# A change to a kernel

A Trainium2 kernel in raw Bass. Each change is traced through the code before it is run; then its result is given, and at the end why.

## The inputs

From the reference program:

~~~python
kernel_name = 'mk_flamingo_gated_d1_seqx_r8_3654a6'
~~~

The reference program's inputs, by name, type and shape:

~~~text
x: float32 [8, 128, 256]
ctx_2048: float32 [8, 128, 256]
g_xattn: float32 [1]
g_ffn: float32 [1]
L0_xattn_w: float32 [256]
L0_xattn_u: float32 [256]
L0_ffn_SU_ug: float32 [256]
L0_ffn_SU_dp: float32 [1024]
L0_ffn_Wscale_ug: float32 [2048]
L0_ffn_Wscale_dp: float32 [256]
L0_ffn_W_up: float32 [1024, 256]
L0_ffn_W_gate: float32 [1024, 256]
L0_ffn_W_down: float32 [256, 1024]
~~~

## The kernel

This version passes the check below. Parts that the changes do not touch are left out, as marked.

~~~python
from contextlib import ExitStack
import concourse.bass as bass
from concourse import mybir
F32 = mybir.dt.float32
F32R = mybir.dt.float32r
ALU = mybir.AluOpType
ACT = mybir.ActivationFunctionType
P = 128
NB = 8
C = 256
INTER = 1024
CT = C // P
JT = INTER // P
GB = 2
NG = NB // GB
GT = GB * P
LAST = NG - 1
PASSES = (((0,), range(JT)), ((1,), range(5)), ((1, 2), range(5, JT)), ((3, 2), range(5)), ((3,), range(5, JT)))
ROWS = [(chunks, j) for chunks, js in PASSES for j in js]
SLOTS = len(ROWS)
HOME = (3, 1, 2, 0)
EPS = 1e-5
C_MAX, C_MIN = 56.0, -50.0
M_NEG, M_POS = 0.45, 0.05
SCALE_DP = INTER ** -0.5
V_W, V_U, V_SUG, V_SDP, V_SUP, V_SGATE, V_WDP, V_GATE = 0, 2, 4, 6, 14, 22, 30, 32
NV = 34
WARM = GT
NBANKS = 4
WHOLE = ()
HELD = (0, 1)
RING = 4
NM = JT // 2
PE_STAGES = {
    -1: [("warm", 9), ("keys", 0), ("warm", 5), ("center", 0), ("w", 0), ("warm", 2), ("x_part", 0), ("w", 1), ("w_rest", 0), ("keys", 1), ("w", 2),
        ("w_rest", 1), ("w", 3), ("y_part", 0), ("w_rest", 2), ("ones", 0), ("w_rest", 3), ("m", 0), ("warm_ug", 2), ("keys", 2)],
# ... lines 37 to 41 left out
    10: [("ones", 2)],
    13: [("fwht", 3)],
    14: [("ones", 3)],
}
ACT_STAGES = {
    -1: [("setup", 0), ("own", 0), ("decay", 0), ("keys", 0), ("ratio", 0), ("signs", 0), ("ve1", 1), ("norm1", 1), ("center", 0), ("recip", 0), ("w_hi", 0),
        ("w_hi", 1), ("w_lo", 0), ("w_hi", 2), ("w_lo", 1), ("w_hi", 3), ("keys", 1), ("ve1", 2), ("square", 0), ("ve1", 3), ("w_hi", 4), ("rstd2", 0),
        ("norm1", 2), ("f_hi", 0), ("m_hi", 0), ("w_lo", 2), ("recip", 1), ("w_lo", 3), ("w_hi", 5), ("keys", 2)],
# ... lines 50 to 55 left out
    10: [("exp_block", (("rstd2", 2), ("recip", 3)))],
    11: [("f_hi", 2)],
    13: [("x_hi", 3), ("square", 3)],
    14: [("exp_block", (("rstd2", 3),)), ("f_hi", 3)],
}
DVE_STAGES = {
    -1: [("stats1", 0), ("setup_rows", 0), ("norm1", 0), ("setup_shift", 0), ("stats1", 1), ("outs", 0), ("scan_a", 0), ("mix_den", 0),
        ("av", 0), ("scan_av", 0), ("mix_num", 0), ("estimate", 0), ("newton", 0), ("stats1", 2), ("stats1", 3),
        ("scan_a", 1), ("root", 0), ("f_scaled", 0), ("mix_den", 1), ("f_lo", 0), ("m_lo", 0), ("av", 1), ("scan_av", 1), ("mix_num", 1),
# ... lines 65 to 74 left out
    10: [("root", 2), ("f_scaled", 2), ("f_lo", 2), ("estimate", 3)],
    11: [("newton", 3), ("x1", 3)],
    12: [("out", 0)],
    13: [("x_lo", 3)],
    14: [("root", 3), ("f_scaled", 3), ("f_lo", 3)],
    18: [("out", 1)],
    22: [("out", 2)],
}
POOL_STAGES = {
    -1: [("rstd1", 0), ("rstd1", 1), ("fly", 0), ("fly", 1), ("fly", 2), ("error", 0), ("fly", 3), ("fly", 6), ("rstd1", 2), ("fly", 4), ("rstd1", 3),
        ("fly", 5), ("fly", 7), ("w_lo", 4), ("error", 1), ("w_lo", 5), ("av", 2), ("norm1", 3)],
# ... lines 86 to 91 left out
    9: [("error", 3)],
    12: [("sum", 3)],
}
DOWNS = {
    6: [0], 7: [1], 8: [2], 9: [3], 10: [4], 11: [5], 12: [6, 7], 13: [8, 9], 14: [10, 11], 15: [12], 16: [13], 17: [14], 18: [15], 19: [16],
    20: [17], 21: [18, 19], 22: [20],
}
def stages(table):
    return [part for q in range(-1, SLOTS) for item in table.get(q, []) for part in (item[1] if item[0] == "exp_block" else (item,))]
def places(table, name):
    return [g for n, g in stages(table) if n == name]
def width(q):
    return GT * len(ROWS[q][0])
def first(q, g):
    return g in ROWS[q][0] and not any(g in ROWS[r][0] for r in range(q))
def final(q, g):
    return g in ROWS[q][0] and not any(g in ROWS[r][0] for r in range(q + 1, SLOTS))
UNITS = []
for q in range(SLOTS):
    n = width(q) // GT
    u = UNITS[-1][-1] + 1 if UNITS else 0
    u += u % n
    UNITS.append(range(u, u + n))
FILLS = []
# ... lines 116 to 119 left out
INDEX = {item: n for n, item in enumerate(FILLS)}
HALVES = [item for item in FILLS if item[0] in ("gate", "up")]
FILLED = {item: n + 1 for n, item in enumerate(HALVES)}
W_HI, M_HI = (places(ACT_STAGES, n) for n in ("w_hi", "m_hi"))
W_FULL, W_REST = (places(PE_STAGES, n) for n in ("w", "w_rest"))
X_HI = places(ACT_STAGES, "x_hi")
M_FULL = places(PE_STAGES, "m")
SHARED = ("norm1", "av", "error", "w_lo", "m_lo", "fly", "x_lo")
ON_DVE = {n: places(DVE_STAGES, n) for n in SHARED}
ON_POOL = {n: places(POOL_STAGES, n) for n in SHARED}
ON_ACT = {n: places(ACT_STAGES, n) for n in SHARED}
def build(nc, x, xt, ct, rows, consts, weights, w_down, out):
    with ExitStack() as stack:
        def sb(name, shape, dt=F32):
            return stack.enter_context(nc.sbuf_tensor(name, shape, dt))
        def bank(name):
            return stack.enter_context(nc.psum_tensor(name, [P, 512], F32))
        def sem(name):
            return stack.enter_context(nc.semaphore(name))
        X = sb("X", [P, NB, C])
        XT = sb("XT", [P, NG, CT, GT])
        V = sb("V", [P, NG, CT, GB, P])
        VR = sb("VR", [1, C])
        HI = sb("HI", [P, 3 * P + NV])
        STEP = sb("STEP", [P, GT])
        STEPR = sb("STEPR", [P, GT], F32R)
        WPLUS = sb("WPLUS", [P, C], F32R)
        TG = sb("TG", [P, 2])
        DEC, SUMU, CUR, RATIO, MPOS, NEGM, OUTS = (sb(n, [P, CT]) for n in ("DEC", "SUMU", "CUR", "RATIO", "MPOS", "NEGM", "OUTS"))
        NHALF = sb("NHALF", [P, GB])
        EPSC = sb("EPSC", [P, 1])
        ONES = sb("ONES", [P, P])
        MEAN, OWN = (sb(n, [P, P], F32R) for n in ("MEAN", "OWN"))
        GG = sb("GG", [P, CT, CT, P], F32R)
        AT = sb("AT", [P, CT, CT, P], F32R)
        D0 = sb("D0", [P, CT, GB, P])
        ALPHA = sb("ALPHA", [P, JT])
        WN = sb("WN", [P, 2, JT, C])
        WTH = sb("WTH", [P, 2, JT, CT, P], F32R)
        WTL = sb("WTL", [P, 2, JT, CT, P], F32R)
        DN = sb("DN", [P, JT, C])
        NI = sb("NI", [P, P], F32R)
        DB = sb("DB", [P, JT, C])
        MH = sb("MH", [P, JT, C], F32R)
        ML = sb("ML", [P, JT, C], F32R)
# ... lines 165 to 167 left out
        EA = sb("EA", [P, NG - len(HELD), CT, GB, P])
        SQ = sb("SQ", [P, CT * GT + 1])
        SP_ = sb("SP_", [P, CT * GT + 1])
        YT = sb("YT", [P, CT, GT])
        DEN, R0 = (sb(n, [P, 2, CT, GB, P]) for n in ("DEN", "R0"))
        XH = sb("XH", [P, CT, GT], F32R)
        XL = sb("XL", [P, CT, GT], F32R)
        FSQ = sb("FSQ", [P, CT, GT])
        FSUM = sb("FSUM", [P, GT])
        RR, RB = (sb(n, [P, GT]) for n in ("RR", "RB"))
        FN = sb("FN", [P, CT, GT])
        FH = sb("FH", [P, NG, CT, GT], F32R)
        FL = sb("FL", [P, NG, CT, GT], F32R)
        S = sb("S", [P, RING * GT])
        H = sb("H", [P, RING * GT])
        HH = sb("HH", [P, JT, 2 * GT], F32R)
        HL = sb("HL", [P, JT, 2 * GT], F32R)
        UG = [bank(f"UG{i}") for i in range(NBANKS)]
        OD = bank("OD")
        KZ = bank("KZ")
        FX = bank("FX")
        VB = bank("VB")
        HAD, NEG, IDENT, VT = HI[:, 0:P], HI[:, P:2 * P], HI[:, 2 * P:3 * P], HI[:, 3 * P:3 * P + NV]
# ... lines 191 to 193 left out
        const_in, row_in, down_in, stored = (sem(n) for n in ("const_in", "row_in", "down_in", "stored"))
# ... lines 195 to 201 left out
        filled, m_full, m_hi, w_full, w_hi, w_left, ni_ready = (sem(n) for n in (
            "filled", "m_full", "m_hi", "w_full", "w_hi", "w_left", "ni_ready"))
        by_dve, by_pool, by_act = ({n: sem(f"{n}_{e}") for n in SHARED} for e in ("dve", "pool", "act"))
        stats1, mv1, ve1, nm1, rstd1, shifted, k_turned, a_ready = (sem(n) for n in (
            "stats1", "mv1", "ve1", "nm1", "rstd1", "shifted", "k_turned", "a_ready"))
        scanned_a, scanned_v, den_ready, av_ready, num_ready = (sem(n) for n in ("scanned_a", "scanned_v", "den_ready", "av_ready", "num_ready"))
        ln_ready, r0_ready, y0_ready, y_ready, y_first = (sem(n) for n in ("ln_ready", "r0_ready", "y0_ready", "y_ready", "y_first"))
        x1_first, x1_ready, x_hi, f_full, squared, summed, v_full, log_ready, rr_ready = (sem(n) for n in (
            "x1_first", "x1_ready", "x_hi", "f_full", "squared", "summed", "v_full", "log_ready", "rr_ready"))
        e_ready, f_scaled, f_hi, f_lo = (sem(n) for n in ("e_ready", "f_scaled", "f_hi", "f_lo"))
        silu_ready, h_ready, h_hi, h_lo, down_full, out_ready, emptied = (sem(n) for n in (
            "silu_ready", "h_ready", "h_hi", "h_lo", "down_full", "out_ready", "emptied"))
        def arrival(g):
            return min(g, 2)
        def total(g, t):
            if g == 0:
                return OD[:, t * GT:(t + 1) * GT]
            side = int(g == 2)
            return (KZ, OD)[t][:, side * GT:(side + 1) * GT]
        def totals(q, t):
            if len(ROWS[q][0]) == 1:
                return total(ROWS[q][0][0], t)
            return (KZ, OD)[t][:, :]
        def homes(q):
            at = [HOME[g] for g in ROWS[q][0]]
            return slice(at[0], at[-1] + 1, at[1] - at[0]) if len(at) > 1 else slice(at[0], at[0] + 1)
        def fill(item):
            if item[0] == "m":
                return (KZ, KZ, VB, OD)[M_FULL.index(item[1])]
            return UG[INDEX[item] % NBANKS]
        def ring(tile, q):
            u = UNITS[q][0] % RING
            return tile[:, u * GT:u * GT + width(q)]
        def before(q):
            return max([r for r in range(q) for u in UNITS[r] if u + RING in UNITS[q]], default=-1)
        def gate_part(q):
            return fill(("up", q))[:, 0:GT] if width(q) == GT else fill(("gate", q))[:, :]
        def up_part(q):
            return fill(("up", q))[:, GT:2 * GT] if width(q) == GT else fill(("up", q))[:, :]
        def wait_bank_free(eng, item):
            if item[0] == "m":
                k = M_FULL.index(item[1])
                if k == 0:
                    eng.wait_ge(a_ready, 2)
                elif k == 1:
                    wait_shared(eng, "m_lo", M_FULL[0])
                elif k == 2:
                    eng.wait_ge(a_ready, 3)
                else:
                    eng.wait_ge(x1_ready, 1)
                return
            n = INDEX[item] - NBANKS
            if n >= 0:
                kind, k = FILLS[n]
                if kind == "up":
                    eng.wait_ge(h_ready, k + 1)
                elif kind == "gate":
                    eng.wait_ge(silu_ready, k + 1)
                else:
                    wait_shared(eng, kind + "_lo", k)
        def wait_shared(eng, name, *items):
            for on, done in ((ON_DVE, by_dve), (ON_POOL, by_pool), (ON_ACT, by_act)):
                counts = [on[name].index(n) + 1 for n in items if n in on[name]]
                if counts:
                    eng.wait_ge(done[name], max(counts))
        def w_part(tile, n):
            m, j = n % 2, 2 * (n // 2)
            return tile[:, m, j:j + 2, :, :].rearrange("p j t q -> p (j t q)")
        def n_part(n):
            return WN[:, n % 2, 2 * (n // 2):2 * (n // 2) + 2, :].rearrange("p j c -> p (j c)")
        def m_part(tile, a):
            return tile[:, 2 * a:2 * a + 2, :].rearrange("p j c -> p (j c)")
        def exps(g):
            if g in HELD:
                return OD[:, :].rearrange("p (t b q) -> p t b q", t=CT, b=GB)
            return EA[:, g - len(HELD), :, :, :]
        def values(g):
            if g in HELD:
                return OD[:, :].rearrange("p (t b q) -> p t b q", t=CT, b=GB)
            return V[:, g, :, :, :]
        def states(tile):
            return tile[:, 0:CT * GT].rearrange("p (t b q) -> p t b q", t=CT, b=GB)
        def lanes(tile):
            return tile.rearrange("p t b q -> p (t b) q")
        def normalise(eng, g, done):
            eng.wait_ge(rstd1, g + 1)
            for b in range(GB):
                n = GB * g + b
                i = eng.tensor_scalar(X[:, n, :], X[:, n, :], MV1[:, n, 0:1], RS1[:, n:n + 1], ALU.subtract, ALU.mult)
            i.then_inc(done, 1)
        def multiply_values(eng, g, done):
            eng.wait_ge(ctx_in[arrival(g)], 16)
            if g in HELD:
                eng.wait_ge(den_ready, g + 1)
            else:
                eng.wait_ge(a_ready, g + 1)
            eng.tensor_tensor(lanes(values(g)), lanes(exps(g)), lanes(V[:, g, :, :, :]), ALU.mult).then_inc(done, 1)
        def reciprocal_error(eng, g, done):
            eng.wait_ge(r0_ready, g + 1)
            eng.tensor_tensor(lanes(DEN[:, g % 2, :, :, :]), lanes(DEN[:, g % 2, :, :, :]), lanes(R0[:, g % 2, :, :, :]), ALU.mult).then_inc(done, 1)
        def split_weight(eng, n, done):
            eng.wait_ge(w_hi, W_HI.index(n) + 1)
            src = fill(("w", n))[:, :] if n in W_FULL else n_part(n)
            eng.tensor_tensor(w_part(WTL, n), src, w_part(WTH, n).bitcast(F32), ALU.subtract).then_inc(done, 1)
        def split_x1(eng, g, done):
            eng.wait_ge(x_hi, X_HI.index(g) + 1)
            if X_HI.index(g):
                eng.wait_ge(f_full, g)
            eng.tensor_tensor(XL[:, :, :], XT[:, g, :, :], XH[:, :, :].bitcast(F32), ALU.subtract).then_inc(done, 1)
        def fly(eng, n, done):
            level, h, sign = n // 4, n // 2 % 2, n % 2
            half = slice(h * JT // 2, (h + 1) * JT // 2)
            if level:
                wait_shared(eng, "fly", 2 * h, 2 * h + 1)
                s, d = (a[:, half, :].rearrange("p (two r) c -> p two (r c)", two=2) for a in (DB, DN))
                eng.tensor_tensor(d[:, sign, :], s[:, 0, :], s[:, 1, :], ALU.subtract if sign else ALU.add).then_inc(done, 1)
            else:
                eng.wait_ge(down_in, 16)
                s, d = (a[:, half, :].rearrange("p (i two) c -> p i two c", two=2) for a in (DN, DB))
                eng.tensor_tensor(d[:, :, sign, :], s[:, :, 0, :], s[:, :, 1, :], ALU.subtract if sign else ALU.add).then_inc(done, 1)
        block = stack.enter_context(nc.Block())
        @block.sync
        def _(sp):
            def load_x(i):
                b = slice(GB * i, GB * (i + 1) if i < 2 else NB)
                sp.dma_start(X[:, b, :], x[:, b, :]).then_inc(x_in[i], 16)
            def load_xt(i):
                g = slice(i, i + 1 if i < 2 else NG)
                sp.dma_start(XT[:, g, :, :], xt[:, g, :, :]).then_inc(xt_in[i], 16)
            def load_ctx(i):
                g = slice(i, i + 1 if i < 2 else NG)
                sp.dma_start(V[:, g, :, :, :], ct[:, g, :, :, :]).then_inc(ctx_in[i], 16)
            def load_w(m, h):
                j = slice(h * JT // 2, (h + 1) * JT // 2)
                sp.dma_start(WN[:, m, j, :], weights[:, m, j, :]).then_inc(w_in[m, h], 16)
            load_x(0)
            sp.dma_start(VR[:, :], rows).then_inc(row_in, 16)
            sp.dma_start(HI[:, :], consts).then_inc(const_in, 16)
            load_x(1)
            load_ctx(0)
            sp.dma_start(DN[:, :, :], w_down).then_inc(down_in, 16)
            load_w(0, 0)
            load_xt(0)
            load_w(1, 0)
            load_x(2)
            load_w(0, 1)
            load_w(1, 1)
            load_ctx(1)
            load_xt(1)
            load_ctx(2)
            load_xt(2)
            for g in range(LAST):
                sp.wait_ge(out_ready, CT * (g + 1))
                sp.dma_start(out[:, g, :, :], XT[:, g, :, :]).then_inc(stored, 16)
            for t in range(CT):
                sp.wait_ge(out_ready, CT * LAST + t + 1)
                sp.dma_start(out[:, LAST, t, :], XT[:, LAST, t, :]).then_inc(stored, 16)
            sp.wait_ge(stored, 16 * (LAST + CT))
        @block.gpsimd
        def _(pool):
            pool.memset(ONES[:, :], 1.0 / C).then_inc(ones_set, 1)
            pool.memset(WPLUS[:, :].bitcast(F32), 0.0).then_inc(plus_clear, 1)
            pool.iota(STEP[:, :].rearrange("p (b q) -> p b q", b=GB), [[0, GB], [-1, P]], 0, 0, allow_small_or_imprecise_dtypes=True).then_inc(steps_set, 1)
            pool.wait_ge(steps_set, 1)
            pool.tensor_copy(STEPR[:, :], STEP[:, :]).then_inc(steps_r, 1)
            pool.memset(D0[:, :, :, :], 0.0).then_inc(d_clear, 1)
            pool.memset(NHALF[:, :], -0.5).then_inc(half, 1)
            pool.memset(MEAN[:, :].bitcast(F32), -1.0 / C).then_inc(ones_set, 1)
            pool.memset(SQ[:, 0:1], 0.0).then_inc(pads, 1)
            pool.memset(SP_[:, 0:1], 0.0).then_inc(pads, 1)
            pool.memset(EPSC[:, :], EPS * C).then_inc(eps_set, 1)
            def stage(name, g):
                if name == "rstd1":
                    pool.wait_ge(half, 1)
                    pool.wait_ge(ve1, g + 1)
                    pool.tensor_tensor(RS1[:, GB * g:GB * (g + 1)], VE1[:, GB * g:GB * (g + 1)], NHALF[:, :], ALU.pow).then_inc(rstd1, 1)
                elif name == "fly":
                    fly(pool, g, by_pool["fly"])
                elif name == "x1_first":
                    pool.wait_ge(f_full, 1)
                    pool.tensor_tensor(XT[:, 0, :, :], XT[:, 0, :, :], YT[:, :, :], ALU.add).then_inc(x1_first, 1)
                elif name == "norm1":
                    normalise(pool, g, by_pool["norm1"])
                elif name == "w_lo":
                    split_weight(pool, g, by_pool["w_lo"])
                elif name == "av":
                    multiply_values(pool, g, by_pool["av"])
                elif name == "error":
                    reciprocal_error(pool, g, by_pool["error"])
                elif name == "x_lo":
                    split_x1(pool, g, by_pool["x_lo"])
                elif name == "sum":
                    pool.wait_ge(squared, CT + g)
                    if g > 2:
                        pool.wait_ge(v_full, g)
                    pool.tensor_tensor(FSUM[:, :], FSQ[:, 0, :], FSQ[:, 1, :], ALU.add).then_inc(summed, 1)
            for q in range(-1, SLOTS):
                if q >= 0:
                    n = width(q)
                    pool.wait_ge(h_hi, q + 1)
                    pool.tensor_tensor(HL[:, q % JT, 0:n], ring(H, q), HH[:, q % JT, 0:n].bitcast(F32), ALU.subtract).then_inc(h_lo, 1)
                for name, g in POOL_STAGES.get(q, []):
                    stage(name, g)
        @block.scalar
        def _(act):
            def stage(name, g):
# ... lines 408 to 505 left out
                elif name == "rstd2":
# ... lines 507 to 511 left out
                    if g:
                        act.wait_ge(e_ready, 3 * g)
                    act.activation(RR[:, :], RR[:, :], ACT.Exp, scale=-0.5).then_inc(rr_ready, 1)
                elif name == "f_hi":
                    for t in range(CT):
                        act.wait_ge(f_scaled, CT * g + t + 1)
                        act.activation(FH[:, HOME[g], t, :], FN[:, t, :], ACT.Copy).then_inc(f_hi, 1)
            def hi(q):
                n = width(q)
                act.wait_ge(h_ready, q + 1)
                act.activation(HH[:, q % JT, 0:n], ring(H, q), ACT.Copy).then_inc(h_hi, 1)
            def gate(q):
                j = ROWS[q][1]
                if q == 0:
                    act.preload_act_table_set("silu_and_others")
                if before(q) >= 0:
                    act.wait_ge(h_ready, before(q) + 1)
                act.wait_ge(filled, FILLED["up" if width(q) == GT else "gate", q])
                act.activation(ring(S, q), gate_part(q), ACT.Silu, scale=VT[:, V_SGATE + j:V_SGATE + j + 1]).then_inc(silu_ready, 1)
                if q:
                    hi(q - 1)
# ... lines 533 to 539 left out
        def _(dve):
            def setup_rows():
                dve.wait_ge(row_in, 16)
                dve.wait_ge(plus_clear, 1)
                dve.tensor_scalar(WPLUS[0:1, :], VR[:, :], 0.0, None, ALU.max).then_inc(wplus, 1)
                dve.wait_ge(wplus, 1)
                dve.scalar_tensor_tensor(out=WPLUS[32:33, :], in0=VR[:, :], scalar=0.0, in1=WPLUS[0:1, :].bitcast(F32),
                                         op0=ALU.max, op1=ALU.subtract).then_inc(wplus, 1)
                dve.wait_ge(const_in, 16)
                dve.tensor_scalar(DEC[:, :], VT[:, V_W:V_W + CT], 0.0, None, ALU.min).then_inc(decay_low, 1)
            def setup_shift():
                dve.wait_ge(const_in, 16)
                dve.scalar_tensor_tensor(out=SUMU[:, :], in0=VT[:, V_W:V_W + CT], scalar=0.0, in1=VT[:, V_U:V_U + CT],
                                         op0=ALU.max, op1=ALU.add).then_inc(c_ready, 1)
                dve.wait_ge(c_ready, 1)
                dve.tensor_scalar(CUR[:, :], SUMU[:, :], C_MAX, C_MIN, ALU.min, ALU.max).then_inc(c_ready, 1)
                dve.wait_ge(c_ready, 2)
                dve.tensor_scalar(MPOS[:, :], CUR[:, :], 0.0, -M_POS, ALU.max, ALU.mult).then_inc(m_ready, 1)
                dve.wait_ge(m_ready, 1)
                dve.scalar_tensor_tensor(out=NEGM[:, :], in0=CUR[:, :], scalar=-M_NEG, in1=MPOS[:, :], op0=ALU.mult, op1=ALU.add).then_inc(m_ready, 1)
            def scan(tile, g, steps, done):
                dve.tensor_tensor_scan(tile[:, 1:CT * GT + 1], D0[:, :, :, :].rearrange("p t b q -> p (t b q)"), steps,
                                       0.0, ALU.mult, ALU.add).then_inc(done, 1)
                dve.wait_ge(done, 2 * g + 1)
                dve.memset(tile[:, P:CT * GT:P], 0.0).then_inc(done, 1)
            def stage(name, g):
# ... lines 566 to 652 left out
                elif name == "root":
                    var = VB[:, 0:GT]
                    dve.wait_ge(rr_ready, g + 1)
                    dve.scalar_tensor_tensor(out=var, in0=var, scalar=EPS * C, in1=RR[:, :], op0=ALU.add, op1=ALU.mult).then_inc(e_ready, 1)
                    dve.wait_ge(e_ready, 3 * g + 1)
                    dve.tensor_tensor(var, var, RR[:, :], ALU.mult).then_inc(e_ready, 1)
                    dve.wait_ge(e_ready, 3 * g + 2)
                    dve.scalar_tensor_tensor(out=RB[:, :], in0=var, scalar=3.0, in1=RR[:, :], op0=ALU.subtract, op1=ALU.mult).then_inc(e_ready, 1)
                elif name == "f_scaled":
                    dve.wait_ge(e_ready, 3 * g + 3)
                    if g:
                        dve.wait_ge(f_hi, CT * g)
                        dve.wait_ge(f_lo, g)
                    for t in range(CT):
                        dve.scalar_tensor_tensor(out=FN[:, t, :], in0=FX[:, t * GT:(t + 1) * GT], scalar=-0.5, in1=RB[:, :],
                                                 op0=ALU.mult, op1=ALU.mult).then_inc(f_scaled, 1)
                elif name == "f_lo":
                    dve.wait_ge(f_hi, CT * (g + 1))
                    dve.tensor_tensor(FL[:, HOME[g], :, :], FN[:, :, :], FH[:, HOME[g], :, :].bitcast(F32), ALU.subtract).then_inc(f_lo, 1)
# ... lines 672 to 675 left out
                elif name == "m_lo":
                    dve.wait_ge(m_hi, M_HI.index(g) + 1)
                    dve.tensor_tensor(m_part(ML, g), fill(("m", g))[:, :], m_part(MH, g).bitcast(F32), ALU.subtract).then_inc(by_dve["m_lo"], 1)
            def out_of(g, t):
                dve.wait_ge(down_full, g + 1 if g < LAST else LAST + 1 + t)
                if g == 0:
                    dve.wait_ge(x1_first, 1)
                dve.scalar_tensor_tensor(out=XT[:, g, t, :], in0=total(g, t), scalar=OUTS[:, t:t + 1], in1=XT[:, g, t, :],
                                         op0=ALU.mult, op1=ALU.add).then_inc(out_ready, 1)
                if g == 1:
                    dve.wait_ge(out_ready, CT * g + t + 1)
                    dve.memset(total(LAST, t), 0.0).then_inc(emptied, 1)
            def hidden(q):
                j, n = ROWS[q][1], width(q)
                dve.wait_ge(silu_ready, q + 1)
                if n > GT:
                    dve.wait_ge(filled, FILLED["up", q])
                if q == 0:
                    dve.wait_ge(alpha, 1)
                    dve.wait_ge(outs, 1)
                if before(q) >= 0:
                    dve.wait_ge(h_lo, before(q) + 1)
                dve.scalar_tensor_tensor(out=ring(H, q), in0=ring(S, q), scalar=ALPHA[:, j:j + 1], in1=up_part(q),
                                         op0=ALU.mult, op1=ALU.mult).then_inc(h_ready, 1)
            for q in range(-1, SLOTS):
                if q >= 0:
                    hidden(q)
                for name, g in DVE_STAGES.get(q, []):
                    if name == "out":
                        for t in range(CT):
                            out_of(g, t)
                    else:
                        stage(name, g)
# ... lines 709 to 711 left out
        def _(pe):
            def stage(name, g):
# ... lines 714 to 781 left out
                elif name == "w_rest":
                    pe.wait_ge(w_hi, W_HI.index(g) + 1)
                    pe.wait_ge(ni_ready, 1)
                    pe.matmul(fill(("w", g))[:, :], NI[:, :], w_part(WTH, g), start=False, stop=True, skip_group_check=True).then_inc(w_left, 1)
                elif name == "fwht":
                    pe.wait_ge(f_scaled, CT * g)
# ... lines 788 to 803 left out
                elif name == "ones":
                    if g == 1:
                        pe.wait_ge(squared, CT + 1)
                        wait_shared(pe, "m_lo", M_FULL[2])
                        for t in range(CT):
                            i = pe.matmul(VB[:, 0:GT], ONES[:, :], FSQ[:, t, :], start=(t == 0), stop=(t == CT - 1))
                    elif g:
                        pe.wait_ge(e_ready, 3 * g)
# ... lines 812 to 819 left out
            def up(q):
                chunks, j = ROWS[q]
                n = width(q)
                new = max([g for g in chunks if first(q, g)], default=None)
                wait_bank_free(pe, ("up" if n == GT else "gate", q))
                fresh = q < JT and j % 2 == 0
                if fresh:
                    pe.wait_ge(w_hi, max(W_HI.index(j), W_HI.index(j + 1)) + 1)
                def product(m, w, f, t, start, stop):
                    dst = gate_part(q) if m == 0 else up_part(q)
                    return pe.matmul(dst.rearrange("p (g n) -> p g n", n=GT), w[:, m, j, t, :], f[:, homes(q), t, :],
                                     start=start, stop=stop, skip_group_check=True)
                if n == GT:
                    for t in range(CT):
                        if new is not None:
                            pe.wait_ge(f_hi, CT * new + t + 1)
                        for m in range(2):
                            product(m, WTH, FH, t, t == m == 0, False)
                    if fresh:
                        wait_shared(pe, "w_lo", j, j + 1)
                    for m in range(2):
                        for t in range(CT):
                            product(m, WTL, FH, t, False, False)
                    if new is not None:
                        pe.wait_ge(f_lo, new + 1)
                    for m in range(2):
                        for t in range(CT):
                            a = product(m, WTH, FL, t, False, t == CT - 1)
                    a.then_inc(filled, 1)
                else:
                    for m in range(2):
                        if m:
                            wait_bank_free(pe, ("up", q))
                        elif new is not None:
                            pe.wait_ge(f_hi, CT * (new + 1))
                        for w, f in ((WTH, FH), (WTL, FH), (WTH, FL)):
                            if m == 0 and f is FL and new is not None:
                                pe.wait_ge(f_lo, new + 1)
                            for t in range(CT):
                                a = product(m, w, f, t, w is WTH and f is FH and t == 0, f is FL and t == CT - 1)
                        a.then_inc(filled, 1)
            def down_part(q, t):
                chunks, j = ROWS[q]
                begins = first(q, 0) and t == 0 or first(q, 1)
                ends = [g for g in chunks if final(q, g)]
                for k, (m, h) in enumerate(((MH, HH), (ML, HH), (MH, HL))):
                    a = pe.matmul(totals(q, t), m[:, j, t * P:(t + 1) * P], h[:, q % JT, 0:width(q)],
                                  start=(begins and k == 0), stop=(bool(ends) and k == 2), skip_group_check=True)
                if ends and (t == CT - 1 or LAST in ends):
                    a.then_inc(down_full, 1)
            def down(q):
                j = ROWS[q][1]
                pe.wait_ge(h_lo, q + 1)
                if q < JT and j % 2 == 0:
                    wait_shared(pe, "m_lo", j // 2)
                for t in range(CT):
                    if first(q, 0) and t == 0:
                        wait_shared(pe, "m_lo", M_FULL[3])
                    elif first(q, 1) and t == 0:
                        pe.wait_ge(a_ready, NG)
                    elif first(q, 1):
                        pe.wait_ge(out_ready, CT)
                    elif first(q, LAST):
                        pe.wait_ge(emptied, t + 1)
                    elif final(q - 1, 2):
                        pe.wait_ge(out_ready, CT * 2 + t + 1)
                    down_part(q, t)
            for q in range(-1, SLOTS):
                if q >= 0:
                    up(q)
                for r in DOWNS.get(q, []):
                    down(r)
                for name, g in PE_STAGES.get(q, []):
                    stage(name, g)
            left = range(max(r for rs in DOWNS.values() for r in rs) + 1, SLOTS)
            for t in range(CT):
                for r in left[:-1]:
                    pe.wait_ge(h_lo, r + 1)
                    if final(r - 1, 2):
                        pe.wait_ge(out_ready, CT * 2 + t + 1)
                    down_part(r, t)
                if t == 0:
                    pe.wait_ge(h_lo, SLOTS)
                    down_part(SLOTS - 1, 0)
            down_part(SLOTS - 1, 1)
def hadamard(n):
    import numpy as np
    h = np.ones((1, 1), np.float32)
    while h.shape[0] < n:
        h = np.block([[h, h], [h, -h]])
    return h
def kernel(**inputs):
# ... lines 912 to 914 left out
    def turned(a):
        return np.ascontiguousarray(np.asarray(a).reshape(NG, GB, P, CT, P).transpose(4, 0, 3, 1, 2).reshape(P, NG, CT, GT))
# ... lines 917 to 933 left out
    args = [nc.dram_tensor(n, a.shape, F32, kind="ExternalInput").ap() for n, a in arrays.items()]
    out = nc.dram_tensor("out_0", (P, NG, CT, GT), F32, kind="ExternalOutput").ap()
# ... lines 936 to 939 left out
~~~

## The check

Each version is built for the chip and then run in the instruction-level simulator with its race detector on. The run must end, and the outputs must be finite and agree with the reference within bounds. A version can fail by a data race, a semaphore race, a deadlock, NaN or inf, wrong values, a read of memory that it has not written, or a refusal by the build. The simulator fills memory that was never written with NaN and refuses most reads of bytes that still belong to an earlier tile.

## Change 1, to the kernel above

~~~diff
--- before.py
+++ after.py
@@ -14,11 +14,9 @@
 GB = 2
 NG = NB // GB
 GT = GB * P
-LAST = NG - 1
-PASSES = (((0,), range(JT)), ((1,), range(5)), ((1, 2), range(5, JT)), ((3, 2), range(5)), ((3,), range(5, JT)))
-ROWS = [(chunks, j) for chunks, js in PASSES for j in js]
-SLOTS = len(ROWS)
-HOME = (3, 1, 2, 0)
+GROUPS = ((0,), (1,), (2,), (3,))
+LAST = len(GROUPS) - 1
+SLOTS = len(GROUPS) * JT
 EPS = 1e-5
 C_MAX, C_MIN = 56.0, -50.0
 M_NEG, M_POS = 0.45, 0.05
@@ -27,41 +25,43 @@
 NV = 34
 WARM = GT
 NBANKS = 4
+LAG = 6
+TAIL = 3
 WHOLE = ()
 HELD = (0, 1)
 RING = 4
 NM = JT // 2
 PE_STAGES = {
     -1: [("warm", 9), ("keys", 0), ("warm", 5), ("center", 0), ("w", 0), ("warm", 2), ("x_part", 0), ("w", 1), ("w_rest", 0), ("keys", 1), ("w", 2),
-        ("w_rest", 1), ("w", 3), ("y_part", 0), ("w_rest", 2), ("ones", 0), ("w_rest", 3), ("m", 0), ("warm_ug", 2), ("keys", 2)],
+        ("y_part", 0), ("w_rest", 1), ("w", 3), ("ones", 0), ("m", 0), ("w_rest", 2), ("keys", 2), ("w_rest", 3)],
     1: [("m", 1)],
     2: [("m", 2)],
     3: [("m", 3), ("fwht", 1)],
     4: [("keys", 3), ("ones", 1)],
     9: [("fwht", 2)],
-    10: [("ones", 2)],
-    13: [("fwht", 3)],
-    14: [("ones", 3)],
+    12: [("ones", 2)],
+    17: [("fwht", 3)],
+    19: [("ones", 3)],
 }
 ACT_STAGES = {
     -1: [("setup", 0), ("own", 0), ("decay", 0), ("keys", 0), ("ratio", 0), ("signs", 0), ("ve1", 1), ("norm1", 1), ("center", 0), ("recip", 0), ("w_hi", 0),
-        ("w_hi", 1), ("w_lo", 0), ("w_hi", 2), ("w_lo", 1), ("w_hi", 3), ("keys", 1), ("ve1", 2), ("square", 0), ("ve1", 3), ("w_hi", 4), ("rstd2", 0),
-        ("norm1", 2), ("f_hi", 0), ("m_hi", 0), ("w_lo", 2), ("recip", 1), ("w_lo", 3), ("w_hi", 5), ("keys", 2)],
+        ("w_hi", 1), ("w_lo", 0), ("w_hi", 2), ("keys", 1), ("ve1", 2), ("square", 0), ("w_lo", 1), ("w_hi", 3), ("ve1", 3), ("rstd2", 0),
+        ("norm1", 2), ("w_hi", 4), ("f_hi", 0), ("m_hi", 0), ("w_lo", 2), ("recip", 1), ("w_lo", 3), ("w_hi", 5), ("keys", 2)],
     1: [("m_hi", 1), ("w_hi", 6), ("x_hi", 1)],
     2: [("m_hi", 2), ("w_hi", 7)],
     3: [("m_hi", 3), ("square", 1)],
     4: [("exp_block", (("recip", 2), ("rstd2", 1), ("keys", 3))), ("f_hi", 1)],
     6: [("x_hi", 2)],
     9: [("square", 2)],
-    10: [("exp_block", (("rstd2", 2), ("recip", 3)))],
-    11: [("f_hi", 2)],
-    13: [("x_hi", 3), ("square", 3)],
-    14: [("exp_block", (("rstd2", 3),)), ("f_hi", 3)],
+    12: [("exp_block", (("rstd2", 2), ("recip", 3))), ("f_hi", 2)],
+    15: [("x_hi", 3)],
+    17: [("square", 3)],
+    19: [("exp_block", (("rstd2", 3),)), ("f_hi", 3)],
 }
 DVE_STAGES = {
     -1: [("stats1", 0), ("setup_rows", 0), ("norm1", 0), ("setup_shift", 0), ("stats1", 1), ("outs", 0), ("scan_a", 0), ("mix_den", 0),
         ("av", 0), ("scan_av", 0), ("mix_num", 0), ("estimate", 0), ("newton", 0), ("stats1", 2), ("stats1", 3),
-        ("scan_a", 1), ("root", 0), ("f_scaled", 0), ("mix_den", 1), ("f_lo", 0), ("m_lo", 0), ("av", 1), ("scan_av", 1), ("mix_num", 1),
+        ("scan_a", 1), ("mix_den", 1), ("root", 0), ("f_scaled", 0), ("f_lo", 0), ("m_lo", 0), ("av", 1), ("scan_av", 1), ("mix_num", 1),
         ("estimate", 1), ("newton", 1), ("x1", 1)],
     0: [("scan_a", 2)],
     1: [("mix_den", 2), ("x_lo", 1), ("m_lo", 1)],
@@ -72,46 +72,31 @@
     6: [("x_lo", 2), ("scan_a", 3)],
     8: [("mix_den", 3), ("scan_av", 3)],
     9: [("mix_num", 3)],
-    10: [("root", 2), ("f_scaled", 2), ("f_lo", 2), ("estimate", 3)],
-    11: [("newton", 3), ("x1", 3)],
-    12: [("out", 0)],
-    13: [("x_lo", 3)],
-    14: [("root", 3), ("f_scaled", 3), ("f_lo", 3)],
-    18: [("out", 1)],
-    22: [("out", 2)],
+    12: [("root", 2), ("f_scaled", 2), ("f_lo", 2), ("estimate", 3)],
+    13: [("newton", 3), ("x1", 3)],
+    15: [("x_lo", 3)],
+    19: [("root", 3), ("f_scaled", 3), ("f_lo", 3)],
 }
 POOL_STAGES = {
-    -1: [("rstd1", 0), ("rstd1", 1), ("fly", 0), ("fly", 1), ("fly", 2), ("error", 0), ("fly", 3), ("fly", 6), ("rstd1", 2), ("fly", 4), ("rstd1", 3),
-        ("fly", 5), ("fly", 7), ("w_lo", 4), ("error", 1), ("w_lo", 5), ("av", 2), ("norm1", 3)],
+    -1: [("rstd1", 0), ("rstd1", 1), ("fly", 0), ("fly", 1), ("fly", 2), ("error", 0), ("fly", 3), ("fly", 6), ("fly", 4), ("rstd1", 2),
+        ("fly", 5), ("rstd1", 3), ("fly", 7), ("w_lo", 4), ("error", 1), ("w_lo", 5), ("av", 2), ("norm1", 3)],
     1: [("w_lo", 6)],
     2: [("w_lo", 7)],
     3: [("error", 2)],
     5: [("av", 3)],
     6: [("x1_first", 0)],
     8: [("sum", 2)],
-    9: [("error", 3)],
-    12: [("sum", 3)],
-}
-DOWNS = {
-    6: [0], 7: [1], 8: [2], 9: [3], 10: [4], 11: [5], 12: [6, 7], 13: [8, 9], 14: [10, 11], 15: [12], 16: [13], 17: [14], 18: [15], 19: [16],
-    20: [17], 21: [18, 19], 22: [20],
+    11: [("error", 3)],
+    17: [("sum", 3)],
 }
 def stages(table):
     return [part for q in range(-1, SLOTS) for item in table.get(q, []) for part in (item[1] if item[0] == "exp_block" else (item,))]
 def places(table, name):
     return [g for n, g in stages(table) if n == name]
+def group(q):
+    return q // JT
 def width(q):
-    return GT * len(ROWS[q][0])
-def first(q, g):
-    return g in ROWS[q][0] and not any(g in ROWS[r][0] for r in range(q))
-def final(q, g):
-    return g in ROWS[q][0] and not any(g in ROWS[r][0] for r in range(q + 1, SLOTS))
-UNITS = []
-for q in range(SLOTS):
-    n = width(q) // GT
-    u = UNITS[-1][-1] + 1 if UNITS else 0
-    u += u % n
-    UNITS.append(range(u, u + n))
+    return GT * len(GROUPS[group(q)])
 FILLS = []
 for q in range(-1, SLOTS):
     if q >= 0:
@@ -175,7 +160,7 @@
         FSQ = sb("FSQ", [P, CT, GT])
         FSUM = sb("FSUM", [P, GT])
         RR, RB = (sb(n, [P, GT]) for n in ("RR", "RB"))
-        FN = sb("FN", [P, CT, GT])
+        FN = sb("FN", [P, GT])
         FH = sb("FH", [P, NG, CT, GT], F32R)
         FL = sb("FL", [P, NG, CT, GT], F32R)
         S = sb("S", [P, RING * GT])
@@ -209,31 +194,23 @@
         x1_first, x1_ready, x_hi, f_full, squared, summed, v_full, log_ready, rr_ready = (sem(n) for n in (
             "x1_first", "x1_ready", "x_hi", "f_full", "squared", "summed", "v_full", "log_ready", "rr_ready"))
         e_ready, f_scaled, f_hi, f_lo = (sem(n) for n in ("e_ready", "f_scaled", "f_hi", "f_lo"))
-        silu_ready, h_ready, h_hi, h_lo, down_full, out_ready, emptied = (sem(n) for n in (
-            "silu_ready", "h_ready", "h_hi", "h_lo", "down_full", "out_ready", "emptied"))
+        silu_ready, h_ready, h_hi, h_lo, down_full, out_ready = (sem(n) for n in (
+            "silu_ready", "h_ready", "h_hi", "h_lo", "down_full", "out_ready"))
         def arrival(g):
             return min(g, 2)
         def total(g, t):
-            if g == 0:
-                return OD[:, t * GT:(t + 1) * GT]
-            side = int(g == 2)
-            return (KZ, OD)[t][:, side * GT:(side + 1) * GT]
-        def totals(q, t):
-            if len(ROWS[q][0]) == 1:
-                return total(ROWS[q][0][0], t)
-            return (KZ, OD)[t][:, :]
-        def homes(q):
-            at = [HOME[g] for g in ROWS[q][0]]
-            return slice(at[0], at[-1] + 1, at[1] - at[0]) if len(at) > 1 else slice(at[0], at[0] + 1)
+            if g == LAST:
+                return (FX, VB)[t][:, 0:GT * len(GROUPS[g])]
+            return (OD, KZ)[g % 2][:, t * GT:(t + 1) * GT]
         def fill(item):
             if item[0] == "m":
                 return (KZ, KZ, VB, OD)[M_FULL.index(item[1])]
             return UG[INDEX[item] % NBANKS]
         def ring(tile, q):
-            u = UNITS[q][0] % RING
-            return tile[:, u * GT:u * GT + width(q)]
+            n, places = width(q), RING * GT // width(q)
+            return tile[:, q % places * n:(q % places + 1) * n]
         def before(q):
-            return max([r for r in range(q) for u in UNITS[r] if u + RING in UNITS[q]], default=-1)
+            return q - RING
         def gate_part(q):
             return fill(("up", q))[:, 0:GT] if width(q) == GT else fill(("gate", q))[:, :]
         def up_part(q):
@@ -283,6 +260,10 @@
             return tile[:, 0:CT * GT].rearrange("p (t b q) -> p t b q", t=CT, b=GB)
         def lanes(tile):
             return tile.rearrange("p t b q -> p (t b) q")
+        def scaled(g, t):
+            if t:
+                return FX[:, GT:2 * GT]
+            return VB[:, GT:2 * GT] if g else FN[:, :]
         def normalise(eng, g, done):
             eng.wait_ge(rstd1, g + 1)
             for b in range(GB):
@@ -355,7 +336,7 @@
                 sp.dma_start(out[:, g, :, :], XT[:, g, :, :]).then_inc(stored, 16)
             for t in range(CT):
                 sp.wait_ge(out_ready, CT * LAST + t + 1)
-                sp.dma_start(out[:, LAST, t, :], XT[:, LAST, t, :]).then_inc(stored, 16)
+                sp.dma_start(out[:, GROUPS[LAST][0]:NG, t, :], XT[:, GROUPS[LAST][0]:NG, t, :]).then_inc(stored, 16)
             sp.wait_ge(stored, 16 * (LAST + CT))
         @block.gpsimd
         def _(pool):
@@ -515,13 +496,13 @@
                 elif name == "f_hi":
                     for t in range(CT):
                         act.wait_ge(f_scaled, CT * g + t + 1)
-                        act.activation(FH[:, HOME[g], t, :], FN[:, t, :], ACT.Copy).then_inc(f_hi, 1)
+                        act.activation(FH[:, g, t, :], scaled(g, t), ACT.Copy).then_inc(f_hi, 1)
             def hi(q):
                 n = width(q)
                 act.wait_ge(h_ready, q + 1)
                 act.activation(HH[:, q % JT, 0:n], ring(H, q), ACT.Copy).then_inc(h_hi, 1)
             def gate(q):
-                j = ROWS[q][1]
+                j = q % JT
                 if q == 0:
                     act.preload_act_table_set("silu_and_others")
                 if before(q) >= 0:
@@ -660,15 +641,13 @@
                     dve.scalar_tensor_tensor(out=RB[:, :], in0=var, scalar=3.0, in1=RR[:, :], op0=ALU.subtract, op1=ALU.mult).then_inc(e_ready, 1)
                 elif name == "f_scaled":
                     dve.wait_ge(e_ready, 3 * g + 3)
-                    if g:
-                        dve.wait_ge(f_hi, CT * g)
-                        dve.wait_ge(f_lo, g)
-                    for t in range(CT):
-                        dve.scalar_tensor_tensor(out=FN[:, t, :], in0=FX[:, t * GT:(t + 1) * GT], scalar=-0.5, in1=RB[:, :],
+                    for t in range(CT):
+                        dve.scalar_tensor_tensor(out=scaled(g, t), in0=FX[:, t * GT:(t + 1) * GT], scalar=-0.5, in1=RB[:, :],
                                                  op0=ALU.mult, op1=ALU.mult).then_inc(f_scaled, 1)
                 elif name == "f_lo":
-                    dve.wait_ge(f_hi, CT * (g + 1))
-                    dve.tensor_tensor(FL[:, HOME[g], :, :], FN[:, :, :], FH[:, HOME[g], :, :].bitcast(F32), ALU.subtract).then_inc(f_lo, 1)
+                    for t in range(CT):
+                        dve.wait_ge(f_hi, CT * g + t + 1)
+                        dve.tensor_tensor(FL[:, g, t, :], scaled(g, t), FH[:, g, t, :].bitcast(F32), ALU.subtract).then_inc(f_lo, 1)
                 elif name == "fly":
                     fly(dve, g, by_dve["fly"])
                 elif name == "w_lo":
@@ -677,16 +656,14 @@
                     dve.wait_ge(m_hi, M_HI.index(g) + 1)
                     dve.tensor_tensor(m_part(ML, g), fill(("m", g))[:, :], m_part(MH, g).bitcast(F32), ALU.subtract).then_inc(by_dve["m_lo"], 1)
             def out_of(g, t):
+                xg = XT[:, GROUPS[g][0]:GROUPS[g][-1] + 1, t, :]
                 dve.wait_ge(down_full, g + 1 if g < LAST else LAST + 1 + t)
                 if g == 0:
                     dve.wait_ge(x1_first, 1)
-                dve.scalar_tensor_tensor(out=XT[:, g, t, :], in0=total(g, t), scalar=OUTS[:, t:t + 1], in1=XT[:, g, t, :],
+                dve.scalar_tensor_tensor(out=xg, in0=total(g, t).rearrange("p (g n) -> p g n", n=GT), scalar=OUTS[:, t:t + 1], in1=xg,
                                          op0=ALU.mult, op1=ALU.add).then_inc(out_ready, 1)
-                if g == 1:
-                    dve.wait_ge(out_ready, CT * g + t + 1)
-                    dve.memset(total(LAST, t), 0.0).then_inc(emptied, 1)
             def hidden(q):
-                j, n = ROWS[q][1], width(q)
+                j, n = q % JT, width(q)
                 dve.wait_ge(silu_ready, q + 1)
                 if n > GT:
                     dve.wait_ge(filled, FILLED["up", q])
@@ -700,12 +677,11 @@
             for q in range(-1, SLOTS):
                 if q >= 0:
                     hidden(q)
+                if q >= JT + LAG and (q - LAG) % JT == 0:
+                    for t in range(CT):
+                        out_of((q - LAG) // JT - 1, t)
                 for name, g in DVE_STAGES.get(q, []):
-                    if name == "out":
-                        for t in range(CT):
-                            out_of(g, t)
-                    else:
-                        stage(name, g)
+                    stage(name, g)
             for t in range(CT):
                 out_of(LAST, t)
         @block.tensor
@@ -784,7 +760,7 @@
                     pe.wait_ge(ni_ready, 1)
                     pe.matmul(fill(("w", g))[:, :], NI[:, :], w_part(WTH, g), start=False, stop=True, skip_group_check=True).then_inc(w_left, 1)
                 elif name == "fwht":
-                    pe.wait_ge(f_scaled, CT * g)
+                    pe.wait_ge(f_lo, CT * g)
                     if g in WHOLE:
                         pe.wait_ge(x1_ready, g)
                         for t in range(CT):
@@ -808,7 +784,7 @@
                         for t in range(CT):
                             i = pe.matmul(VB[:, 0:GT], ONES[:, :], FSQ[:, t, :], start=(t == 0), stop=(t == CT - 1))
                     elif g:
-                        pe.wait_ge(e_ready, 3 * g)
+                        pe.wait_ge(f_lo, CT * g)
                         pe.wait_ge(summed, g - 1)
                         i = pe.matmul(VB[:, 0:GT], ONES[:, :], FSUM[:, :], start=True, stop=True)
                     else:
@@ -818,21 +794,24 @@
                             i = pe.matmul(VB[:, 0:GT], ONES[:, :], FSQ[:, t, :], start=(t == 0), stop=(t == CT - 1))
                     i.then_inc(v_full, 1)
             def up(q):
-                chunks, j = ROWS[q]
+                g, j = divmod(q, JT)
                 n = width(q)
-                new = max([g for g in chunks if first(q, g)], default=None)
-                wait_bank_free(pe, ("up" if n == GT else "gate", q))
-                fresh = q < JT and j % 2 == 0
+                chunks = slice(GROUPS[g][0], GROUPS[g][-1] + 1)
+                if n == GT:
+                    wait_bank_free(pe, ("up", q))
+                else:
+                    wait_bank_free(pe, ("gate", q))
+                fresh = g == 0 and j % 2 == 0
                 if fresh:
                     pe.wait_ge(w_hi, max(W_HI.index(j), W_HI.index(j + 1)) + 1)
                 def product(m, w, f, t, start, stop):
                     dst = gate_part(q) if m == 0 else up_part(q)
-                    return pe.matmul(dst.rearrange("p (g n) -> p g n", n=GT), w[:, m, j, t, :], f[:, homes(q), t, :],
+                    return pe.matmul(dst.rearrange("p (g n) -> p g n", n=GT), w[:, m, j, t, :], f[:, chunks, t, :],
                                      start=start, stop=stop, skip_group_check=True)
                 if n == GT:
                     for t in range(CT):
-                        if new is not None:
-                            pe.wait_ge(f_hi, CT * new + t + 1)
+                        if j == 0:
+                            pe.wait_ge(f_hi, CT * GROUPS[g][-1] + t + 1)
                         for m in range(2):
                             product(m, WTH, FH, t, t == m == 0, False)
                     if fresh:
@@ -840,68 +819,65 @@
                     for m in range(2):
                         for t in range(CT):
                             product(m, WTL, FH, t, False, False)
-                    if new is not None:
-                        pe.wait_ge(f_lo, new + 1)
-                    for m in range(2):
-                        for t in range(CT):
+                    for t in range(CT):
+                        if j == 0:
+                            pe.wait_ge(f_lo, CT * GROUPS[g][-1] + t + 1)
+                        for m in range(2):
                             a = product(m, WTH, FL, t, False, t == CT - 1)
                     a.then_inc(filled, 1)
                 else:
                     for m in range(2):
                         if m:
                             wait_bank_free(pe, ("up", q))
-                        elif new is not None:
-                            pe.wait_ge(f_hi, CT * (new + 1))
+                        if j == 0 and m == 0:
+                            pe.wait_ge(f_hi, CT * (GROUPS[g][-1] + 1))
                         for w, f in ((WTH, FH), (WTL, FH), (WTH, FL)):
-                            if m == 0 and f is FL and new is not None:
-                                pe.wait_ge(f_lo, new + 1)
+                            if j == 0 and m == 0 and f is FL:
+                                pe.wait_ge(f_lo, CT * (GROUPS[g][-1] + 1))
                             for t in range(CT):
                                 a = product(m, w, f, t, w is WTH and f is FH and t == 0, f is FL and t == CT - 1)
                         a.then_inc(filled, 1)
             def down_part(q, t):
-                chunks, j = ROWS[q]
-                begins = first(q, 0) and t == 0 or first(q, 1)
-                ends = [g for g in chunks if final(q, g)]
+                g, j = divmod(q, JT)
+                n = width(q)
                 for k, (m, h) in enumerate(((MH, HH), (ML, HH), (MH, HL))):
-                    a = pe.matmul(totals(q, t), m[:, j, t * P:(t + 1) * P], h[:, q % JT, 0:width(q)],
-                                  start=(begins and k == 0), stop=(bool(ends) and k == 2), skip_group_check=True)
-                if ends and (t == CT - 1 or LAST in ends):
+                    a = pe.matmul(total(g, t), m[:, j, t * P:(t + 1) * P], h[:, j, 0:n],
+                                  start=(j == 0 and k == 0 and (t == 0 or g == LAST)), stop=(j == JT - 1 and k == 2), skip_group_check=True)
+                if j == JT - 1 and (t == CT - 1 or g == LAST):
                     a.then_inc(down_full, 1)
             def down(q):
-                j = ROWS[q][1]
+                g, j = divmod(q, JT)
                 pe.wait_ge(h_lo, q + 1)
                 if q < JT and j % 2 == 0:
                     wait_shared(pe, "m_lo", j // 2)
                 for t in range(CT):
-                    if first(q, 0) and t == 0:
-                        wait_shared(pe, "m_lo", M_FULL[3])
-                    elif first(q, 1) and t == 0:
-                        pe.wait_ge(a_ready, NG)
-                    elif first(q, 1):
-                        pe.wait_ge(out_ready, CT)
-                    elif first(q, LAST):
-                        pe.wait_ge(emptied, t + 1)
-                    elif final(q - 1, 2):
-                        pe.wait_ge(out_ready, CT * 2 + t + 1)
+                    if j == 0 and (t == 0 or g == LAST):
+                        user = g - 2
+                        if g == LAST:
+                            pe.wait_ge(f_lo, CT * NG)
+                        elif user >= 0:
+                            pe.wait_ge(out_ready, CT * (user + 1))
+                        elif user == -1:
+                            pe.wait_ge(a_ready, NG)
+                        else:
+                            wait_shared(pe, "m_lo", M_FULL[3])
                     down_part(q, t)
             for q in range(-1, SLOTS):
                 if q >= 0:
                     up(q)
-                for r in DOWNS.get(q, []):
-                    down(r)
+                if q >= LAG:
+                    down(q - LAG)
                 for name, g in PE_STAGES.get(q, []):
                     stage(name, g)
-            left = range(max(r for rs in DOWNS.values() for r in rs) + 1, SLOTS)
-            for t in range(CT):
-                for r in left[:-1]:
-                    pe.wait_ge(h_lo, r + 1)
-                    if final(r - 1, 2):
-                        pe.wait_ge(out_ready, CT * 2 + t + 1)
-                    down_part(r, t)
-                if t == 0:
-                    pe.wait_ge(h_lo, SLOTS)
-                    down_part(SLOTS - 1, 0)
-            down_part(SLOTS - 1, 1)
+            for q in range(SLOTS - LAG, SLOTS - 1):
+                pe.wait_ge(h_lo, q + 1)
+                down_part(q, 0)
+            for q in range(SLOTS - LAG, SLOTS - LAG + TAIL):
+                down_part(q, 1)
+            pe.wait_ge(h_lo, SLOTS)
+            down_part(SLOTS - 1, 0)
+            for q in range(SLOTS - LAG + TAIL, SLOTS):
+                down_part(q, 1)
 def hadamard(n):
     import numpy as np
     h = np.ones((1, 1), np.float32)
~~~

### Trace

1. Hunks in order.
- Constants: `PASSES`, `ROWS` and `HOME` go. `GROUPS` has four single chunks, LAST=3, SLOTS=32, LAG=6, TAIL=3.
- Stage tables: PE's prologue moves `y_part`, `m 0` and `w_rest`, and drops `warm_ug`. ACT's `keys 1` and `square 0` come earlier. DVE's `mix_den 1` precedes `root 0`. Chunk 2 and 3 stages move to 12..19. `DOWNS` goes.
- `width` is always 256. `UNITS` goes.
- `FN` shrinks to [P,GT]. `emptied` goes. `total`, `ring`, `before` and the new `scaled` choose places.
- `f_hi`, `f_scaled` and `f_lo` use `scaled`, and `f_lo` counts 2 per chunk.
- `out_of`, `up`, `down_part`, `down` and the tail are rewritten. The `fwht` and `ones` waits become `f_lo`.

2. Names. No printed line of the new version names `ROWS`, `HOME`, `UNITS`, `first`, `final` or `emptied`. `places` inside `ring` is a local there, while the module function is called outside. The remaining bodies of kernel and stage are partly left out.

3. S and H ring. `places`=4, so q=0,3,4,31 take slots 0,3,0,3. `before(4)`=0: gate waits `h_ready` 1 and hidden waits `h_lo` 1, which implies both readers of H slot 0 (hi and the HL subtraction) finished. At q=31, before is 27 and the waits are for 28. Matched.

4. HH and HL have 8 slots. hi(8) overwrites slot 0, read by down(0). hi(8) runs inside gate(9) after `filled` for up(9). PE's order is up(6), down(0), ..., up(9), and the Trainium skill's TensorE page says matmuls complete in program order. So down(0) is finished. For q=31, hi(31) lies after gate(31), whose filled count follows down(24), later than down(23). HL(q) is written after `h_hi`, hence later still.

5. Does the `f_lo` count agree everywhere? It now rises 2 per chunk: 2,4,6,8. `fwht` g waits `CT*g`: 2,4,6. `ones` 2 and 3 wait 4 and 6. up(8) waits for 3,4; up(16) for 5,6; up(24) for 7,8. down(24) waits `CT * NG`=8. Every printed user has the new scale.

6. `scaled` in PSUM. Chunk 0 uses FN for t=0 and FX[:,256:512] for t=1; later chunks use VB[:,256:512] for t=0. The f_scaled instruction has one PSUM input (FX), and RB in SBUF; f_lo has one PSUM input, and FH in SBUF. Both write fp32 or SBUF. The t=1 product is in place over an identical range.

7. Bank collisions in that chain. After f_scaled t=0, ACT reads VB while DVE works in FX on t=1. Then f_lo t=0 waits for `f_hi` 2g+1, so ACT is finished with VB; ACT may read FX then, DVE reads VB. f_lo t=1 waits for 2g+2. At no moment do both hold one bank.

8. Are VB's upper half and FX free when written or refilled? VB held `m` number 2; `ones` 1 waits `m_lo` for it, and f_scaled 1 follows through rr_ready. fwht 2 rewrites FX after f_lo 4, which implies f_hi 4. fwht 1 needs f_lo 2. `ones` 1 starts after squared CT+1, thus after fwht 1 and after root 0's reads. The removed f_scaled waits for FN are unneeded: FN is written once, and the VB half is rewritten only behind `ones` g, which waited f_lo.

9. Accumulators. Chunk 0: OD, two halves, start only at t=0. The start clears the bank's bits, so t=1 without it overwrites, and both then accumulate. Chunk 1: KZ after a_ready 4. Chunk 2: OD after out_ready 2, both halves of chunk 0 read. Chunk 3: FX and VB, each with its own start, after f_lo 8. That count implies f_hi 8, so neither ACT nor DVE still uses those banks.

10. DVE reads of totals. q=14 calls out_of(0); down(7) was issued at PE q=13, giving down_full 1. q=22: out_of(1), down(15) at 21. q=30: out_of(2), down(23) at 29. While DVE reads OD, PE writes KZ; while KZ, OD only after the earlier reads; while chunk 2's OD, FX or VB.

11. Tail. The loop has done downs 0..25. t=0 takes 26..30, t=1 takes 26..28, then h_lo 32, 31 at t=0 (down_full 4), then t=1 on 29..31 (down_full 5). out_of(3,0) waits 4 and out_of(3,1) waits 5. DVE reads FX while PE writes VB. Each (q,t) occurs once. sp waits 7,8 on out_ready and 16*5 on stored, matching three plus two stores.

12. Prologue cycle? PE: w 2, y_part, w_rest 1, w 3, ones, m 0, w_rest 2, keys 2, w_rest 3. ACT's w_hi 2, square 0, w_lo 1, w_hi 3 need only earlier PE entries. rstd2 0 needs ones 0. norm1 2 needs pool rstd1 2 behind fly 4; that needs ve1 2, already issued. f_hi 0 needs DVE root 0 behind mix_den 1, whose input is keys 1. PE keys 2 reuses VB after root 0; m_hi 0 and DVE m_lo 0 depend on no w_rest 3. ACT w_lo 3 needs w_rest 3 after keys 2's PE part, whose norm1 2 is earlier on ACT. The full wait lists of keys and mix_den are left out; the printed order shows no cycle.

13. Later stages. Pool error 3 at 11 needs recip 3 at ACT 12. ACT gets there after gate(12), needing h_ready 9 and PE up(12); rstd2 2 needs `ones` 2 at PE 12, which needs down(6), i.e. h_lo 7. Pool has passed HL(11), so no cycle. newton 3 at DVE 13 follows. x_hi 3 and x_lo 3 at 15 precede fwht 3 at 17. sum 3 at pool 17 needs square 3 at ACT 17 and v_full 3. `ones` 3 at 19, rstd2 3, root 3, f_hi 3 and f_lo 3 all lie at 19, before up(24).

14. Does ACT keys 1, moved earlier, overwrite OD in use by chunk 0? The stage body holding its wait is left out, but the wait travels with the stage; DVE's mix_num 0 needs nothing ACT issues after keys 1. No deadlock shows.

15. Shapes. XT[:, g:g+1, t, :] is [P,1,256], as is the rearranged total. The up product uses f[:, g:g+1, t, :], also [P,1,256]. SBUF use falls.

16. Forecast: no printed line gives a fault. The riskiest new access is scaled data in VB and FX, later chunk 3's accumulators, closed by `pe.wait_ge(f_lo, CT * NG)` and by `fwht`'s `pe.wait_ge(f_lo, CT * g)`. The residual risk sits in the reordered prologue, whose bodies are unseen. A pass is expected.

Verdict before the run: it passes the check (chance of passing: 85 in 100).

### Result

The version passed the check.

## Why change 1 passed

A near version failed with a data race:

~~~text
PsumBankConflict: PSUM bank conflict (core 0): Activation READ(FX) and the earlier DVE WRITE(FX) both use PSUM bank 6, partitions 0-31, and nothing orders them: the earlier instruction is DVE instruction #50 and engine Activation is only synchronized with DVE instructions through #49.
[cut]
~~~

From that version to this one (the hunks that bear on the fault; 4 others are left out):

~~~diff
--- before.py
+++ after.py
@@ -161,4 +161,5 @@
         FSUM = sb("FSUM", [P, GT])
         RR, RB = (sb(n, [P, GT]) for n in ("RR", "RB"))
+        FN = sb("FN", [P, GT])
         FH = sb("FH", [P, NG, CT, GT], F32R)
         FL = sb("FL", [P, NG, CT, GT], F32R)
@@ -260,4 +261,8 @@
         def lanes(tile):
             return tile.rearrange("p t b q -> p (t b) q")
+        def scaled(g, t):
+            if t:
+                return FX[:, GT:2 * GT]
+            return VB[:, GT:2 * GT] if g else FN[:, :]
         def normalise(eng, g, done):
             eng.wait_ge(rstd1, g + 1)
@@ -492,5 +497,5 @@
                     for t in range(CT):
                         act.wait_ge(f_scaled, CT * g + t + 1)
-                        act.activation(FH[:, g, t, :], FX[:, t * GT:(t + 1) * GT], ACT.Copy).then_inc(f_hi, 1)
+                        act.activation(FH[:, g, t, :], scaled(g, t), ACT.Copy).then_inc(f_hi, 1)
             def hi(q):
                 n = width(q)
@@ -638,10 +643,10 @@
                     dve.wait_ge(e_ready, 3 * g + 3)
                     for t in range(CT):
-                        fx = FX[:, t * GT:(t + 1) * GT]
-                        dve.scalar_tensor_tensor(out=fx, in0=fx, scalar=-0.5, in1=RB[:, :],
+                        dve.scalar_tensor_tensor(out=scaled(g, t), in0=FX[:, t * GT:(t + 1) * GT], scalar=-0.5, in1=RB[:, :],
                                                  op0=ALU.mult, op1=ALU.mult).then_inc(f_scaled, 1)
                 elif name == "f_lo":
-                    dve.wait_ge(f_hi, CT * (g + 1))
-                    dve.tensor_tensor(FL[:, g, :, :], FX[:, :].rearrange("p (t n) -> p t n", t=CT), FH[:, g, :, :].bitcast(F32), ALU.subtract).then_inc(f_lo, 1)
+                    for t in range(CT):
+                        dve.wait_ge(f_hi, CT * g + t + 1)
+                        dve.tensor_tensor(FL[:, g, t, :], scaled(g, t), FH[:, g, t, :].bitcast(F32), ALU.subtract).then_inc(f_lo, 1)
                 elif name == "fly":
                     fly(dve, g, by_dve["fly"])
@@ -780,5 +785,5 @@
                             i = pe.matmul(VB[:, 0:GT], ONES[:, :], FSQ[:, t, :], start=(t == 0), stop=(t == CT - 1))
                     elif g:
-                        pe.wait_ge(e_ready, 3 * g)
+                        pe.wait_ge(f_lo, CT * g)
                         pe.wait_ge(summed, g - 1)
                         i = pe.matmul(VB[:, 0:GT], ONES[:, :], FSUM[:, :], start=True, stop=True)
~~~

The fragile place is the hand-over from `f_scaled` to `f_hi`. After the first `f_scaled` increment, ACT starts on t=0 while DVE is still issuing t=1, which reads and writes `FX[:, 256:512]`.

The near version scaled in place through `fx`, so both halves stayed in FX. Its `act.wait_ge(f_scaled, CT * g + t + 1)` ordered ACT only behind the t=0 write. The message reports an ACT read of FX against DVE write #50, with ACT synchronized through #49. Likely #49 is t=0 and #50 is t=1; the message does not name the stage or the chunk. The columns differ but the bank is one. The message treats that as a conflict, and the Trainium skill's PSUM page states the rule per bank and 32-partition quadrant.

Here `return VB[:, GT:2 * GT] if g else FN[:, :]` puts t=0 in another bank or in SBUF. ACT first reads FX at `f_scaled` 2g+2, after both DVE instructions. In `f_lo`, `dve.wait_ge(f_hi, CT * g + t + 1)` lets DVE read VB or FN while ACT may read FX, and lets DVE into FX only after ACT has finished there.

VB now holds scaled data, so `ones` for chunks 2 and 3 waits `f_lo` 4 and 6 instead of `e_ready` 6 and 9. The kernel before the change kept both halves in SBUF, in the larger `FN`.

The trace in hindsight. The forecast was right. Step 7 decided it: it walks ACT and DVE through VB and FX and finds no shared bank, which is the hazard that the near version hit. Step 8 closes the refill of VB and FX.

Step 1 is false in "Chunk 2 and 3 stages move to 12..19": Pool's `("error", 3)` moves from 9 to 11, as step 13 has it. Step 16 names the scaled data in VB and FX as the riskiest access but cites only PE waits, which guard the later reuse of those banks; the near failure was between ACT and DVE.

Steps 12 and 14 rest on left-out bodies of `keys`, `mix_den` and `mix_num`. The pass settles their doubts about deadlock and OD reuse for the simulator only; a chip run is not run.

To carry over. When scaled halves move from SBUF into PSUM and are handed to another engine one at a time, check banks rather than columns: the producer's next half must not touch the bank that the consumer may already be reading, and each refill must wait for the last reader.
